# A change to a kernel

A Trainium2 kernel in raw Bass. Each change is traced through the code before it is run; then its result is given, and at the end why.

## The inputs

The reference program's inputs, by name, type and shape:

~~~text
x: float32 [4, 512, 512]
ctx_2048: float32 [4, 64, 512]
mask_BxS2_ik0: int32 [4, 64]
L0_xattn_Wq: float32 [512, 512]
L0_xattn_bq: float32 [512]
L0_xattn_Wk: float32 [512, 512]
L0_xattn_bk: float32 [512]
L0_xattn_Wv: float32 [512, 512]
L0_xattn_bv: float32 [512]
L0_xattn_Wo: float32 [512, 512]
L0_xattn_bo: float32 [512]
L0_xattn_ln_gamma: float32 [512]
L0_xattn_ln_beta: float32 [512]
L0_xattn_residual_scale: float32 []
L0_ffn_router_w: float32 [8, 512]
L0_ffn_down_w: float32 [8, 16, 512]
L0_ffn_up_w: float32 [8, 512, 16]
~~~

## The kernel

This version passes the check below. Parts that the changes do not touch are left out, as marked.

~~~python
from contextlib import ExitStack
import numpy as np
import concourse.bass as bass
from concourse import mybir
ALU = mybir.AluOpType
ACT = mybir.ActivationFunctionType
AX = mybir.AxisListType
F32 = mybir.dt.float32
F32R = mybir.dt.float32r
I32 = mybir.dt.int32
U8 = mybir.dt.uint8
P = 128
NH = 16
E = 8
EPS = 1e-5
RES_SCALE_MAX = 0.3
CLIP = 50.0
LIM = 10000.0
FLT_MAX = float(np.finfo(np.float32).max)
FLT_MIN = float(np.finfo(np.float32).tiny)
R_STEP = ["S0", "S1", "S2", "S3", "q2", "q3", "S4", "S5", "S6", "S7", "Q0", "W0", "W1", "Q1", "U0", "U1", "U2", "U3",
          "W2", "W3"]
R_FIRST = ["S0", "S1", "S2", "S3", "q2", "q3", "V0", "V1", "S4", "S5", "S6", "S7", "Q0", "W0", "W1", "Q1", "W2", "W3"]
R_LAST = ["S0", "S1", "S2", "S3", "q2", "q3", "S4", "S5", "S6", "S7", "W0", "W1", "U0", "W2", "U1", "W3", "U2", "U3", "U0+", "U1+", "U2+", "U3+"]
R_BEFORE = ["K0", "K1", "K2", "K3", "Q0", "Q1"]
T_STEP = ["n0", "n1", "h0", "h1", "h2", "h3", "n2", "n3", "c0", "c1", "a0", "c2", "c3", "a1"]
T_LAST = ["n0", "n1", "n2", "n3", "c0", "c1", "a0", "c2", "c3", "a1", "n0+", "n1+", "n2+", "n3+", "a0+", "a1+"]
V_LAST = ["f0", "v00", "f1", "v01", "v10", "v11", "v20", "f2", "f3", "v21", "v30", "v31", "f0+", "f1+", "f2+", "f3+"]
V_STEP = ["f0", "f1", "v00", "v01", "v10", "v11", "v20", "v21", "f2", "f3", "v30", "v31"]
CHUNK = ["Q0", "Q1", "q2", "q3"]
BEFORE, AFTER = -1, 4
def steps_of(order, first, last):
    parts = {b: list(order) for b in range(AFTER)}
    parts[0] = [u for u in order if u[0] not in first]
    parts[AFTER - 1] = last
    return parts
class Ring:
    def __init__(self, banks, parts, apart=""):
        self.banks = banks
        self.apart = apart
        self.all = [(part + u.count("+"), u.strip("+")) for part in sorted(parts) for u in parts[part]]
    def kind(self, use):
        return use[0] if use[0] in self.apart else ""
    def bank(self, part, use):
        return self.all.index((part, use)) % self.banks
    def count(self, part, use):
        return sum(self.kind(u) == self.kind(use) for _, u in self.all[:self.all.index((part, use)) + 1])
    def freed(self, part, use):
        at = self.all.index((part, use)) - self.banks
        return None if at < 0 else (self.kind(self.all[at][1]), self.count(*self.all[at]))
def build(nc, x, ctx_t, mask_t, wq_t, bq, wk_t, bk, wv_t, bv, wo_t, bo, gamma, beta, rs, router_t, down_t, up_t, out):
    B, S, H = x.shape
    T = ctx_t.shape[1] // B
    HD = H // NH
    EI = up_t.shape[0]
    EXP_I = EI // E
    KC = H // P
    NT = S // P
    NP = NH // 2
    VW = 2 * HD + 2
    FW = EI + E
    SCALE = 1.0 / float(np.sqrt(HD))
    EXP_HI = float(np.exp(np.float64(CLIP)))
    EXP_LO = float(np.exp(np.float64(-CLIP)))
    ONE = 1.0 + 1e-8
    assert T * 2 == P and H % P == 0 and S == NT * P and HD == 32 and NT == 4 and EI == P
    ring_r = Ring(4, {BEFORE: R_BEFORE, 0: R_FIRST, 1: R_STEP, 2: R_STEP, 3: R_LAST}, apart="SU")
    ring_t = Ring(2, {BEFORE: ["h0", "h1", "h2", "h3"], **steps_of(T_STEP, "na", T_LAST)})
    ring_v = Ring(2, {**steps_of(V_STEP, "f", V_LAST)})
    assert B == AFTER
    stack = ExitStack()
    with stack:
        def sb(name, shape, dt=F32):
            return stack.enter_context(nc.sbuf_tensor(name, shape, dt))
        def sem(name):
            return stack.enter_context(nc.semaphore(name))
        def split(name, shape):
            return sb(name + "_hi", shape, F32R), sb(name + "_lo", shape, F32R)
        xs = sb("xs", [P, B * NT, H])
        stage = sb("stage", [P, 2 * KC, H])
        wq_raw, probs = stage[:, 0:KC, :], stage[:, :, :]
        wv_raw, wo_raw = xs[:, 2 * NT:2 * NT + KC, :], xs[:, 3 * NT:3 * NT + KC, :]
        wk = sb("wk", [P, KC, H])
        att, x1n = wk, wk
        hs = sb("hs", [P, KC, H])
        cen = hs
        ctx_sb = stage[:, KC:KC + 2, :].rearrange("p a n -> p (a n)").rearrange("p (k n) -> p k n", k=KC)
        wq_hi, wq_lo = split("wq", [P, KC, H])
        wo_hi, wo_lo = split("wo", [P, KC, H])
        dr_raw = sb("dr_raw", [P, KC, FW])
# ... lines 91 to 96 left out
        dr_hi, dr_lo = dr_hl[:, :, 0, :], dr_hl[:, :, 1, :]
        up_hi, up_lo = split("up", [EI, H])
# ... lines 99 to 110 left out
        hid_lg = hidden[:, NT * EI:NT * (EI + FW)].rearrange("p (t n) -> p t n", t=NT)
# ... lines 112 to 114 left out
        bv_bc, up_raw = hidden[:, 0:H], hidden[:, H:2 * H]
# ... lines 116 to 147 left out
        n_mv = sb("n_mv", [P, NT, 2])
        n_ve = sb("n_ve", [P, NT])
        n_rstd = sb("n_rstd", [P, NT])
        n_bias = sb("n_bias", [P, NT])
        rz = sb("rz", [P, NT, 2, 4, 2])
        lmax = sb("lmax", [P, NT])
        lsub = sb("lsub", [P, NT, E])
# ... lines 155 to 161 left out
        def banks(name, n):
            return [stack.enter_context(nc.psum_tensor(f"{name}{i}", [P, 512], F32)) for i in range(n)]
        ps_r4 = stack.enter_context(nc.psum_tensor("ps_r", [P, 4 * 512], F32))
        ps_r = [ps_r4[:, 512 * k:512 * (k + 1)] for k in range(4)]
        ps_t, ps_v = banks("ps_t", 2), banks("ps_v", 2)
        x0_in, x0b_in, x1_in, x2_in, x3_in, ctx_in, wq_in, wk_in, wv_in, wo_in, ffn_in = [
            sem(n) for n in ("x0_in", "x0b_in", "x1_in", "x2_in", "x3_in", "ctx_in", "wq_in", "wk_in", "wv_in", "wo_in",
                             "ffn_in")]
# ... lines 170 to 173 left out
        s_full, v_full, v_free = sem("s_full"), sem("v_full"), sem("v_free")
# ... lines 175 to 182 left out
        wq_hi_ok, wq_lo_ok, wo_hi_ok, wo_lo_ok, ffn_hi_ok, ffn_lo_ok = [
            sem(n) for n in ("wq_hi_ok", "wq_lo_ok", "wo_hi_ok", "wo_lo_ok", "ffn_hi_ok", "ffn_lo_ok")]
# ... lines 185 to 189 left out
        rz_ok = sem("rz_ok")
        attt_hi_ok = sem("attt_hi_ok")
        xb_ok = sem("xb_ok")
        d_st_ok, d_mv_ok, d_ve_ok, d_rstd_ok, x1_ok = (
            sem("d_st_ok"), sem("d_mv_ok"), sem("d_ve_ok"), sem("d_rstd_ok"), sem("x1_ok"))
        n_st_ok, n_mv_ok, n_ve_ok, n_rstd_ok, x1n_ok, x1t_hi_ok = (
            sem("n_st_ok"), sem("n_mv_ok"), sem("n_ve_ok"), sem("n_rstd_ok"), sem("x1n_ok"), sem("x1t_hi_ok"))
        tanh_ok, cross_ok, lmax_ok, lsub_ok, lexp_ok = (
            sem("tanh_ok"), sem("cross_ok"), sem("lmax_ok"), sem("lsub_ok"), sem("lexp_ok"))
        diff_ok, beats_ok, rank_ok, kept_ok, lsum_ok, lrec_ok, gate_ok, hid_ok, hidg_ok, hidt_hi_ok = [
# ... lines 200 to 202 left out
        def wide(w):
            return w.rearrange("(k p) n -> p k n", p=P)
        x_tiles = x.rearrange("b (t p) h -> p (b t) h", p=P)
        out_tiles = out.rearrange("b (t p) h -> p (b t) h", p=P)
        def rows(v, n):
            return v.rearrange("(a h) -> a h", a=1).broadcast_to([n, H])
        @block.sync
        def _(sp):
            sp.dma_start(xs[:, 0:2, :], x_tiles[:, 0:2, :]).then_inc(x0_in, 16)
            sp.dma_start(xs[:, 2:NT, :], x_tiles[:, 2:NT, :]).then_inc(x0b_in, 16)
            sp.dma_start(ctx_sb[:, :, :], wide(ctx_t)).then_inc(ctx_in, 16)
            sp.dma_start(wk[:, :, :], wide(wk_t)).then_inc(wk_in, 16)
            sp.dma_start(wq_raw[:, :, :], wide(wq_t)).then_inc(wq_in, 16)
            sp.dma_start(wv_raw[:, :, :], wide(wv_t)).then_inc(wv_in, 16)
# ... lines 217 to 229 left out
            def store(bb, done):
                for t in range(NT):
                    sp.wait_ge(done, NT * bb + t + 1 if done is out_ok else t + 1)
                    sp.dma_start(out_tiles[:, bass.ds(NT * bb + t, 1), :],
                                 xs[:, bass.ds(NT * bb + t, 1), :]).then_inc(stored, 16)
# ... lines 235 to 239 left out
        def _(pe):
            def passes(dst, pairs, start=True, stop=True):
                n = len(pairs)
                for i, (w, m) in enumerate(pairs):
                    last = pe.matmul(dst, w, m, start=start and i == 0, stop=stop and i == n - 1)
                return last
            def three(hi_w, lo_w, hi_m, lo_m):
                return [(hi_w, hi_m), (hi_w, lo_m), (lo_w, hi_m)]
            def take(part, use):
                freed = ring_r.freed(part, use)
                if freed:
                    pe.wait_ge(mm_freed[freed[0]], freed[1])
                return ring_r.bank(part, use)
            def take_one(ring, part, use, free):
                freed = ring.freed(part, use)
                if freed:
                    pe.wait_ge(free, freed[1])
                return ring.bank(part, use)
            def transposes(part, use, src):
                bank = ps_t[take_one(ring_t, part, use, t_free)]
                for c in range(len(src)):
                    mmi = pe.transpose(bank[:, c * P:(c + 1) * P], src[c], ident[:, :])
                mmi.then_inc(t_full, 1)
            def chunks(buffer, t):
                return [buffer[:, t, c * P:(c + 1) * P] for c in range(KC)]
            def hs_transpose(part, bb, t):
                pe.wait_ge(hs_ok, NT * bb + t + 1)
                transposes(part, f"h{t}", chunks(hs, t))
            def query(part, m):
                k = take(part, CHUNK[m])
                if m == 0:
                    pe.wait_ge(t_free, ring_t.count(part, "h3"))
                pairs = []
                for c in range(KC):
                    cols = slice(m * P, (m + 1) * P)
                    pairs += three(wq_hi[:, c, cols], wq_lo[:, c, cols], hst_hi[:, :, c, :], hst_lo[:, :, c, :])
                passes(ps_r[k][:, :], pairs).then_inc(mm_full, 1)
            def keys(half):
                for m in range(KC):
                    bank = ps_r[ring_r.bank(BEFORE, f"K{m}")]
                    chunks_in = (2 * half, 2 * half + 1)
                    mmi = passes(bank[:, 0:B * T],
                                 [(wk[:, c, m * P:(m + 1) * P], ctx_clean[:, c, :]) for c in chunks_in],
                                 start=half == 0, stop=half == 1)
                    if half == 1:
                        mmi.then_inc(mm_full, 1)
            def values(j):
                k = take(0, f"V{j}")
                passes(ps_r[k][:, :], [(ctx_clean[:, c, j * P:(j + 1) * P], wv_raw[:, c, :]) for c in range(KC)]
                       ).then_inc(mm_full, 1)
            def scores(b, c):
                uses = [f"S{2 * c + i}" for i in range(2)]
                out = [ps_r[take(b, use)] for use in uses]
                for which, (k_part, q_part) in enumerate(((c, q_hi), (c, q_lo), (KC + c, q_hi))):
                    for i in range(2):
                        r = slice(2 * HD * i, 2 * HD * (i + 1))
                        mmi = pe.matmul(out[i][:, :], kbd[r, k_part, :], q_part[r, c, :],
                                        start=which == 0, stop=which == 2)
                        if which == 2:
                            mmi.then_inc(s_full, 1)
            def weigh(b, t, g):
                k = take_one(ring_v, b, f"v{t}{g}", v_free)
                if t == 0:
                    pe.wait_ge(probs_ok, KC * b + 2 * g + 2)
                for i in range(4):
                    p = 4 * g + i
                    mmi = pe.matmul(ps_v[k][:, i * VW:(i + 1) * VW], probs[:, p, t * P:(t + 1) * P],
                                    vbd[:, b, p, :], start=True, stop=True)
                mmi.then_inc(v_full, 1)
            def att_transpose(b, t):
                pe.wait_ge(v_free, ring_v.count(b, f"v{t}1"))
                transposes(b, f"c{t}", chunks(att, t))
            def project(b, t):
                pe.wait_ge(t_free, ring_t.count(b, f"c{t}"))
                k = take(b, f"W{t}")
                pairs = [(ones_k[:, :], bo_hl[:, :])]
                for c in range(KC):
                    pairs += three(attt_hi[:, t, c, :], attt_lo[:, t, c, :], wo_hi[:, c, :], wo_lo[:, c, :])
                passes(ps_r[k][:, :], pairs).then_inc(mm_full, 1)
            def x1n_transpose(part, bb, t):
                pe.wait_ge(x1n_ok, NT * bb + t + 1)
                transposes(part, f"n{t}", chunks(x1n, t))
            def down(part, tiles):
                for t in tiles:
                    k = take_one(ring_v, part, f"f{t}", v_free)
                    pe.wait_ge(t_free, ring_t.count(part, f"n{t}"))
                    both, cross = ps_v[k][:, 0:2 * FW], ps_v[k][:, FW:2 * FW]
                    for c in range(KC):
                        last = c == KC - 1
                        if last:
                            pe.matmul(cross, x1t_lo[:, t, c, :], dr_hi[:, c, :], start=False, stop=False)
                        mmi = pe.matmul(both, x1t_hi[:, t, c, :], dr_hl[:, c, :, :].rearrange("p a n -> p (a n)"),
                                        start=c == 0, stop=last)
                        if not last:
                            pe.matmul(cross, x1t_lo[:, t, c, :], dr_hi[:, c, :], start=False, stop=False)
                    mmi.then_inc(v_full, 1)
            def hid_transpose(part, bb, j):
                pe.wait_ge(hidg_ok, 2 * bb + j + 1)
                transposes(part, f"a{j}", [hidg[:, 2 * j + i, :] for i in range(2)])
            def up(part, t):
                if t % 2 == 0:
                    pe.wait_ge(t_free, ring_t.count(part, f"a{t // 2}"))
                k = take(part, f"U{t}")
                passes(ps_r[k][:, :], three(hidt_hi[:, t, :], hidt_lo[:, t, :], up_hi[:, :], up_lo[:, :])
                       ).then_inc(u_full, 1)
            def step(b, experts=True):
                pe.wait_ge(kbd_ok, 4 * (b + 1))
                pe.wait_ge(mm_free, ring_r.count(b - 1, "Q0"))
                scores(b, 0)
                pe.wait_ge(mm_free, ring_r.count(b - 1, "Q1"))
                if experts:
                    x1n_transpose(b, b - 1, 0)
                    x1n_transpose(b, b - 1, 1)
                scores(b, 1)
                query(b, 2)
                query(b, 3)
# ... lines 356 to 365 left out
                hs_transpose(b, b + 1, 0)
                hs_transpose(b, b + 1, 1)
                if not experts:
                    pe.wait_ge(mm_free, ring_r.count(0, "V1"))
                weigh(b, 0, 0)
                weigh(b, 0, 1)
                hs_transpose(b, b + 1, 2)
                hs_transpose(b, b + 1, 3)
                weigh(b, 1, 0)
                weigh(b, 1, 1)
                if experts:
                    x1n_transpose(b, b - 1, 2)
                    x1n_transpose(b, b - 1, 3)
                query(b, 0)
                att_transpose(b, 0)
                att_transpose(b, 1)
# ... lines 382 to 404 left out
            def last_step(b):
                pe.wait_ge(kbd_ok, 4 * (b + 1))
                pe.wait_ge(mm_free, ring_r.count(b - 1, "Q0"))
                scores(b, 0)
                pe.wait_ge(mm_free, ring_r.count(b - 1, "Q1"))
                x1n_transpose(b, b - 1, 0)
                scores(b, 1)
                query(b, 2)
                query(b, 3)
                pe.wait_ge(mm_free, ring_r.count(b, "q2"))
                scores(b, 2)
                x1n_transpose(b, b - 1, 1)
                down(b, (0,))
                pe.wait_ge(mm_free, ring_r.count(b, "q3"))
                scores(b, 3)
                weigh(b, 0, 0)
                x1n_transpose(b, b - 1, 2)
                down(b, (1,))
                weigh(b, 0, 1)
                weigh(b, 1, 0)
                weigh(b, 1, 1)
                x1n_transpose(b, b - 1, 3)
                att_transpose(b, 0)
                weigh(b, 2, 0)
                down(b, (2,))
                down(b, (3,))
                att_transpose(b, 1)
                weigh(b, 2, 1)
                project(b, 0)
                hid_transpose(b, b - 1, 0)
                weigh(b, 3, 0)
                att_transpose(b, 2)
                weigh(b, 3, 1)
                project(b, 1)
                up(b, 0)
                att_transpose(b, 3)
                project(b, 2)
                up(b, 1)
                hid_transpose(b, b - 1, 1)
                project(b, 3)
                x1n_transpose(AFTER, b, 0)
                x1n_transpose(AFTER, b, 1)
                down(AFTER, (0,))
                up(b, 2)
                down(AFTER, (1,))
                x1n_transpose(AFTER, b, 2)
                up(b, 3)
                x1n_transpose(AFTER, b, 3)
                down(AFTER, (2,))
                hid_transpose(AFTER, b, 0)
                down(AFTER, (3,))
                up(AFTER, 0)
                up(AFTER, 1)
                hid_transpose(AFTER, b, 1)
                up(AFTER, 2)
                up(AFTER, 3)
# ... lines 461 to 481 left out
        def _(act):
            def hi(part, use, dst, done):
                act.wait_ge(t_full, ring_t.count(part, use))
                c = dst.shape[1]
                act.copy(dst, ps_t[ring_t.bank(part, use)][:, 0:c * P].rearrange("p (c n) -> p c n", c=c)
                         ).then_inc(done, 1)
            def hs_norm(bb, t):
                if bb == 0:
                    act.wait_ge(ln_rstd_ok, 3 * (t // 2) + 3)
                else:
                    act.wait_ge(ln_rstd_ok, 6 + 3 * bb)
                if bb >= 2:
                    act.wait_ge(x1_ok, NT * (bb - 2) + t + 1)
                tile = NT * bb + t
                act.activation(hs[:, t, :], xs[:, bass.ds(tile, 1), :], ACT.Identity,
                               bias=ln_bias[:, bass.ds(tile, 1)], scale=ln_rstd[:, bass.ds(tile, 1)]
                               ).then_inc(hs_ok, 1)
            def x1_norm(bb, t):
                act.wait_ge(n_rstd_ok, 2 * (NT * bb + t + 1))
                act.activation(x1n[:, t, :], xs[:, NT * bb + t, :], ACT.Identity, bias=n_bias[:, t:t + 1],
                               scale=n_rstd[:, t:t + 1]).then_inc(x1n_ok, 1)
            def query_hi(part, m):
                act.wait_ge(mm_full, ring_r.count(part, CHUNK[m]))
                act.activation(q_hi[:, m, :], ps_r[ring_r.bank(part, CHUNK[m])][:, :], ACT.Identity,
                               bias=bq_sb[:, m:m + 1]).then_inc(q_hi_ok, 1)
            def key_hi(m):
                act.wait_ge(mm_full, ring_r.count(BEFORE, f"K{m}"))
                act.activation(k_hl[:, 0, m, :], ps_r[ring_r.bank(BEFORE, f"K{m}")][:, 0:B * T], ACT.Identity,
                               bias=bk_sb[:, m:m + 1]).then_inc(k_hi_ok, 1)
            def exp_scores(b, c):
                k = ring_r.bank(b, f"S{2 * c}")
                act.wait_ge(s_full, NP * b + 2 * c + 2)
                act.activation(probs[:, 2 * c:2 * c + 2, :],
                               ps_r4[:, 512 * k:512 * (k + 2)].rearrange("p (c n) -> p c n", c=2), ACT.Exp, scale=SCALE
                               ).then_inc(exp_ok, 2)
            def hs_hi(part, t):
                hi(part, f"h{t}", hst_hi[:, t, :, :], hst_hi_ok)
            def att_hi(b, t):
                hi(b, f"c{t}", attt_hi[:, t, :, :], attt_hi_ok)
            def x1_hi(part, t):
                hi(part, f"n{t}", x1t_hi[:, t, :, :], x1t_hi_ok)
            def hid_hi(part, j):
                hi(part, f"a{j}", hidt_hi[:, 2 * j:2 * j + 2, :], hidt_hi_ok)
            def hidden_tanh(part, j):
                act.wait_ge(v_free, ring_v.count(part, f"f{2 * j + 1}"))
                act.activation(hid_tanh[:, 2 * j:2 * j + 2, :], hid[:, 2 * j:2 * j + 2, :], ACT.Tanh, scale=0.5
                               ).then_inc(tanh_ok, 1)
            def exp_logits(bb, j):
                act.wait_ge(lsub_ok, 2 * bb + j + 1)
                act.activation(lexp[:, 2 * j:2 * j + 2, :], lsub[:, 2 * j:2 * j + 2, :], ACT.Exp).then_inc(lexp_ok, 1)
            def key_blocks(bb):
                cols = bass.ts(bb, T)
                for h in range(4):
                    r = slice(HD * h, HD * (h + 1))
                    act.copy(kbd[r, :, T * (h % 2):T * (h % 2) + T],
                             k_hl[r, :, :, cols].rearrange("p a c n -> p (a c) n")).then_inc(kbd_ok, 1)
            def cross(part, tiles):
                for t in tiles:
                    act.wait_ge(v_full, ring_v.count(part, f"f{t}"))
                    act.copy(hid_lg[:, t, :], ps_v[ring_v.bank(part, f"f{t}")][:, FW:2 * FW]).then_inc(cross_ok, 1)
            def take_up(part, bb, t):
                act.wait_ge(u_full, ring_r.count(part, f"U{t}"))
                if bb:
                    act.wait_ge(out_ok, NT * (bb - 1) + t + 1)
                act.copy(up_out[:, t, :], ps_r[ring_r.bank(part, f"U{t}")][:, :]).then_inc(u_free, 1)
            def step(b, experts=True):
                exp_scores(b, 0)
# ... lines 549 to 560 left out
                query_hi(b, 3)
                if not experts:
                    act.wait_ge(ffn_in, 48)
                    act.copy(dr_hi[:, :, :], dr_raw[:, :, :]).then_inc(ffn_hi_ok, 1)
                    act.copy(up_hi[:, :], up_raw[:, :]).then_inc(ffn_hi_ok, 1)
                hs_norm(b + 1, 0)
                hs_norm(b + 1, 1)
# ... lines 568 to 577 left out
                if experts:
                    hidden_tanh(b, 0)
                    exp_logits(b - 1, 0)
                    x1_norm(b - 1, 2)
                    x1_norm(b - 1, 3)
                    x1_hi(b, 2)
                    x1_hi(b, 3)
                query_hi(b, 0)
                att_hi(b, 0)
                att_hi(b, 1)
                act.wait_ge(s_full, NP * b + NP)
                key_blocks(b + 1)
                if experts:
                    cross(b, (2, 3))
                    hid_hi(b, 0)
                    hidden_tanh(b, 1)
# ... lines 594 to 598 left out
                    hid_hi(b, 1)
                    for t in range(NT):
                        take_up(b, b - 1, t)
                x1_norm(b, 0)
                x1_norm(b, 1)
            def last_step(b):
                exp_scores(b, 0)
                x1_hi(b, 0)
                exp_scores(b, 1)
                query_hi(b, 2)
                query_hi(b, 3)
                exp_scores(b, 2)
                x1_hi(b, 1)
                cross(b, (0,))
                x1_norm(b - 1, 2)
                exp_scores(b, 3)
                x1_hi(b, 2)
                cross(b, (1,))
                x1_norm(b - 1, 3)
                hidden_tanh(b, 0)
                x1_hi(b, 3)
                att_hi(b, 0)
                cross(b, (2,))
                cross(b, (3,))
                att_hi(b, 1)
                exp_logits(b - 1, 0)
                hid_hi(b, 0)
                hidden_tanh(b, 1)
                att_hi(b, 2)
                x1_norm(b, 0)
                take_up(b, b - 1, 0)
                att_hi(b, 3)
                exp_logits(b - 1, 1)
                hid_hi(b, 1)
                x1_hi(AFTER, 0)
                x1_norm(b, 1)
                x1_hi(AFTER, 1)
                cross(AFTER, (0,))
                take_up(b, b - 1, 1)
                x1_norm(b, 2)
                cross(AFTER, (1,))
                x1_hi(AFTER, 2)
                hidden_tanh(AFTER, 0)
                exp_logits(b, 0)
                x1_norm(b, 3)
                x1_hi(AFTER, 3)
                take_up(b, b - 1, 2)
                cross(AFTER, (2,))
                take_up(b, b - 1, 3)
                hid_hi(AFTER, 0)
                cross(AFTER, (3,))
                hidden_tanh(AFTER, 1)
                exp_logits(b, 1)
                hid_hi(AFTER, 1)
            def wo_high(c):
                act.copy(wo_hi[:, c, :], wo_raw[:, c, :]).then_inc(wo_hi_ok, 1)
            act.wait_ge(rs_step, 1)
            act.activation(act_first[:, :], act_first[:, :], ACT.Exp)
            act.dma_start(bk_sb[:, :], bk).then_inc(bqk_in, 16)
            act.dma_start(bq_sb[:, :], bq).then_inc(bqk_in, 16)
            for half in range(2):
                act.dma_start(mask_sb[half * T:(half + 1) * T, :], mask_t).then_inc(mask_in, 16)
            act.dma_start(rs_raw[:, :], rs.broadcast_to([P, 1])).then_inc(rs_bo_in, 16)
            act.dma_start(bo_raw[0:1, :], rows(bo, 1)).then_inc(rs_bo_in, 16)
            act.dma_start(bo_raw[32:33, :], rows(bo, 1)).then_inc(rs_bo_in, 16)
# ... lines 664 to 687 left out
        def _(dve):
            def hold(semaphore, value):
                dve.wait_ge(semaphore, value)
                dve.nop(nofuse=True)
            def ln_stats(tiles):
                for t in tiles:
                    dve.bn_stats(ln_st[:, t, :], xs[:, t, :]).then_inc(ln_st_ok, 1)
                for t in tiles:
                    dve.wait_ge(ln_st_ok, t + 1)
                    dve.bn_aggr(ln_mv[:, t, :], ln_st[:, t, :]).then_inc(ln_mv_ok, 1)
            def lo(part, use, dst, hi_part, hi_ok, n):
                dve.wait_ge(hi_ok, n)
                c = dst.shape[1]
                src = ps_t[ring_t.bank(part, use)][:, 0:c * P].rearrange("p (c n) -> p c n", c=c)
                dve.tensor_tensor(dst, src, hi_part.bitcast(F32), ALU.subtract).then_inc(t_free, 1)
            def hs_lo(part, bb, t):
                lo(part, f"h{t}", hst_lo[:, t, :, :], hst_hi[:, t, :, :], hst_hi_ok, NT * bb + t + 1)
            def att_lo(b, t):
                lo(b, f"c{t}", attt_lo[:, t, :, :], attt_hi[:, t, :, :], attt_hi_ok, NT * b + t + 1)
            def x1_lo(part, bb, t):
                lo(part, f"n{t}", x1t_lo[:, t, :, :], x1t_hi[:, t, :, :], x1t_hi_ok, NT * bb + t + 1)
            def hid_lo(part, bb, j):
                ts = slice(2 * j, 2 * j + 2)
                lo(part, f"a{j}", hidt_lo[:, ts, :], hidt_hi[:, ts, :], hidt_hi_ok, 2 * bb + j + 1)
            def query_lo(part, bb, m):
                dve.wait_ge(q_hi_ok, KC * bb + m + 1)
                dve.scalar_tensor_tensor(q_lo[:, m, :], ps_r[ring_r.bank(part, CHUNK[m])][:, :], bq_sb[:, m:m + 1],
                                         q_hi[:, m, :].bitcast(F32), ALU.add, ALU.subtract).then_inc(mm_free, 1)
            def key_lo(m):
                dve.wait_ge(k_hi_ok, m + 1)
                dve.scalar_tensor_tensor(k_hl[:, 1, m, :], ps_r[ring_r.bank(BEFORE, f"K{m}")][:, 0:B * T],
                                         bk_sb[:, m:m + 1], k_hl[:, 0, m, :].bitcast(F32), ALU.add, ALU.subtract
                                         ).then_inc(mm_free, 1)
# ... lines 721 to 730 left out
                            dve.wait_ge(v_ok, 3 * (j + 1))
                        dve.tensor_tensor(vbd[rows_out, 2 * j + i, :, s * HD:(s + 1) * HD], src, bias, ALU.add
                                          ).then_inc(mm_free if final else v_ok, 1)
            def clip(b, c):
                ps = slice(2 * c, 2 * c + 2)
                dve.wait_ge(exp_ok, NP * b + 2 * c + 2)
                dve.tensor_scalar(probs[:, ps, :], probs[:, ps, :], EXP_LO, exp_max[:, b:b + 1], ALU.max, ALU.min
                                  ).then_inc(probs_ok, 1)
            def normalise(b, halves):
                def values_of(half):
                    return ps_v[ring_v.bank(b, f"v{half}")][:, 0:4 * VW].rearrange("p (n w) -> p n w", n=4)
                def reciprocals(half):
                    t, g = int(half[0]), int(half[1])
                    dve.wait_ge(v_full, ring_v.count(b, f"v{half}"))
                    dve.reciprocal(rz[:, t, g, :, :], values_of(half)[:, :, 2 * HD:VW]).then_inc(rz_ok, 1)
                def product(half):
                    t, g = int(half[0]), int(half[1])
                    order = [u[1:] for u in V_STEP if u[0] == "v"]
                    dve.wait_ge(rz_ok, 2 * NT * b + order.index(half) + 1)
                    dve.tensor_tensor(att[:, t, 4 * 2 * HD * g:4 * 2 * HD * (g + 1)].rearrange(
                                          "p (n s d) -> p n s d", n=4, s=2),
                                      values_of(half)[:, :, 0:2 * HD].rearrange("p n (s d) -> p n s d", s=2),
                                      rz[:, t, g, :, :].unsqueeze(3).broadcast_to([P, 4, 2, HD]), ALU.mult
                                      ).then_inc(v_free, 1)
                reciprocals(halves[0])
                for half, following in zip(halves, halves[1:]):
# ... lines 757 to 759 left out
            def centre(b, tiles):
# ... lines 761 to 768 left out
                for t in tiles:
                    dve.wait_ge(d_mv_ok, n[t])
                    dve.scalar_tensor_tensor(cen[:, t, :], bank[t][:, :], d_mv[:, t, 0:1], gamma_rs[:, :],
                                             ALU.subtract, ALU.mult).then_inc(mm_free, 1)
            def residual(bb, tiles, centred):
                n = {t: NT * bb + t + 1 for t in tiles}
                x_tile = {t: xs[:, NT * bb + t, :] for t in tiles}
                dve.wait_ge(xb_ok, NT * bb + NT)
                for t in tiles:
                    dve.wait_ge(mm_free, centred[t])
                    dve.wait_ge(d_rstd_ok, n[t])
                    dve.scalar_tensor_tensor(x_tile[t], cen[:, t, :], d_rstd[:, t:t + 1], x_tile[t], ALU.mult, ALU.add
                                             ).then_inc(x1_ok, 1)
                for t in tiles:
                    hold(x1_ok, n[t])
                    dve.bn_stats(n_st[:, t, :], x_tile[t]).then_inc(n_st_ok, 1)
                for t in tiles:
                    hold(n_st_ok, n[t])
                    dve.bn_aggr(n_mv[:, t, :], n_st[:, t, :]).then_inc(n_mv_ok, 1)
            def add_cross(part, bb, tiles):
                for t in tiles:
                    bank = ps_v[ring_v.bank(part, f"f{t}")]
                    dve.wait_ge(cross_ok, NT * bb + t + 1)
                    dve.tensor_tensor(hid_lg[:, t, :], bank[:, 0:FW], hid_lg[:, t, :], ALU.add).then_inc(v_free, 1)
            def largest(part, bb, j):
                n, ts = 2 * bb + j + 1, slice(2 * j, 2 * j + 2)
                dve.wait_ge(v_free, ring_v.count(part, f"f{2 * j + 1}"))
                dve.tensor_reduce(lmax[:, ts], lg[:, ts, :], AX.X, ALU.max).then_inc(lmax_ok, 1)
                dve.wait_ge(lmax_ok, n)
                dve.tensor_tensor(lsub[:, ts, :], lg[:, ts, :], lmax[:, ts].unsqueeze(2).broadcast_to([P, 2, E]),
                                  ALU.subtract).then_inc(lsub_ok, 1)
            def router(part, bb, j):
                add_cross(part, bb, (2 * j, 2 * j + 1))
                largest(part, bb, j)
# ... lines 803 to 831 left out
            def finish(t):
                dve.wait_ge(u_full, ring_r.count(AFTER, f"U{t}"))
                xt = xs[:, NT * (B - 1) + t, :]
                dve.tensor_tensor(xt, ps_r[ring_r.bank(AFTER, f"U{t}")][:, :], xt, ALU.add).then_inc(last_ok, 1)
            def tile_residual(b, t):
                residual(b, (t,), {t: ring_r.count(b, f"W{t}")})
            def last_residual(part):
                residual(part - 1, (2, 3), {t: ring_r.count(part - 1, f"W{t}") for t in (2, 3)})
            def step(b, experts=True):
# ... lines 841 to 859 left out
                    router(b, b - 1, 0)
                clip(b, 3)
                if not experts:
                    dve.wait_ge(gamma_in, 16)
                    dve.tensor_scalar(gamma_rs[:, :], gamma_bc[:, :], rs_sb[:, :], None, ALU.mult).then_inc(rs_step, 1)
                hs_lo(b, b + 1, 0)
                hs_lo(b, b + 1, 1)
# ... lines 867 to 964 left out
            def wq_low(c):
                dve.wait_ge(wq_hi_ok, c + 1)
                dve.tensor_tensor(wq_lo[:, c, :], wq_raw[:, c, :], wq_hi[:, c, :].bitcast(F32), ALU.subtract
                                  ).then_inc(wq_lo_ok, 1)
            def clean(half):
                cs, n = slice(2 * half, 2 * half + 2), 4 * half
                dve.tensor_scalar(ctx_finite[:, cs, :], ctx_sb[:, cs, :], 0.0, 0.0, ALU.mult, ALU.is_equal
                                  ).then_inc(ctx_part, 1)
                dve.tensor_scalar(ctx_lim[:, cs, :], ctx_sb[:, cs, :], -LIM, LIM, ALU.max, ALU.min
                                  ).then_inc(ctx_part, 1)
                dve.tensor_tensor(ctx_notnan[:, cs, :], ctx_sb[:, cs, :], ctx_sb[:, cs, :], ALU.is_equal
                                  ).then_inc(ctx_part, 1)
                dve.wait_ge(ctx_part, n + 3)
                dve.copy_predicated(ctx_clean[:, cs, :], ctx_notnan[:, cs, :], ctx_lim[:, cs, :]).then_inc(ctx_part, 1)
                dve.wait_ge(ctx_part, n + 4)
                dve.copy_predicated(ctx_clean[:, cs, :], ctx_finite[:, cs, :], ctx_sb[:, cs, :]).then_inc(ctx_ok, 1)
# ... lines 981 to 1021 left out
        def _(pool):
# ... lines 1023 to 1035 left out
            def add_beta(bb):
                for t in range(NT):
                    xt = xs[:, NT * bb + t, :]
                    pool.tensor_tensor(xt, xt, beta_bc[:, :], ALU.add).then_inc(xb_ok, 1)
            def residual_powers(bb, tiles):
                for t in tiles:
                    n = NT * bb + t + 1
                    pool.wait_ge(d_mv_ok, n)
                    pool.tensor_scalar(d_ve[:, t:t + 1], d_mv[:, t, 1:2], rs_sq[:, :], EPS, ALU.mult, ALU.add
                                       ).then_inc(d_ve_ok, 1)
                    pool.wait_ge(d_ve_ok, n)
                    pool.tensor_tensor(d_rstd[:, t:t + 1], d_ve[:, t:t + 1], minus_half[:, 0:1], ALU.pow
                                       ).then_inc(d_rstd_ok, 1)
            def x1_powers(bb, tiles):
                for t in tiles:
                    n = NT * bb + t + 1
                    pool.wait_ge(n_mv_ok, n)
                    pool.tensor_scalar(n_ve[:, t:t + 1], n_mv[:, t, 1:2], 1.0, EPS, ALU.mult, ALU.add
                                       ).then_inc(n_ve_ok, 1)
                    pool.wait_ge(n_ve_ok, n)
                    pool.tensor_tensor(n_rstd[:, t:t + 1], n_ve[:, t:t + 1], minus_half[:, 0:1], ALU.pow
                                       ).then_inc(n_rstd_ok, 1)
                    pool.wait_ge(n_rstd_ok, 2 * n - 1)
                    pool.tensor_scalar(n_bias[:, t:t + 1], n_mv[:, t, 0:1], n_rstd[:, t:t + 1], -1.0, ALU.mult, ALU.mult
                                       ).then_inc(n_rstd_ok, 1)
            def add_up(bb, t):
                pool.wait_ge(u_free, NT * bb + t + 1)
                xt = xs[:, NT * bb + t, :]
                pool.tensor_tensor(xt, up_out[:, t, :], xt, ALU.add).then_inc(out_ok, 1)
            def rivals(part, bb, j):
                ts = slice(2 * j, 2 * j + 2)
                mine = lg[:, ts, :].unsqueeze(3).broadcast_to([P, 2, E, E])
                other = lg[:, ts, :].unsqueeze(2).broadcast_to([P, 2, E, E])
                pool.wait_ge(v_free, ring_v.count(part, f"f{2 * j + 1}"))
                pool.tensor_tensor(diff[:, ts, :, :], other, mine, ALU.subtract).then_inc(diff_ok, 1)
            def step(b, experts=True):
                if experts:
                    x1_powers(b - 1, (2, 3))
# ... lines 1074 to 1093 left out
            def last_step(b):
                x1_powers(b - 1, (2,))
                x1_powers(b - 1, (3,))
                rivals(b, b - 1, 0)
                residual_powers(b, (0,))
                rivals(b, b - 1, 1)
                x1_powers(b, (0,))
                residual_powers(b, (1,))
                residual_powers(b, (2,))
                x1_powers(b, (1,))
                residual_powers(b, (3,))
                add_up(b - 1, 0)
                x1_powers(b, (2,))
                add_up(b - 1, 1)
                x1_powers(b, (3,))
                rivals(AFTER, b, 0)
                add_up(b - 1, 2)
                rivals(AFTER, b, 1)
                add_up(b - 1, 3)
            pool.memset(ctx_clean[:, :, :], 0.0).then_inc(zeroed, 1)
            pool.memset(ident[:, :], 0.0).then_inc(zeroed, 1)
            pool.memset(least[:, :, :], -FLT_MIN).then_inc(zeroed, 1)
            pool.wait_ge(zeroed, 3)
            pool.affine_select(out=ident[:, :], in_=ident[:, :], compare_op=ALU.not_equal, fill=1.0, base=0,
                               pattern=[[-1, P]], channel_multiplier=1).then_inc(ident_ok, 1)
# ... lines 1119 to 1139 left out
                pool.wait_ge(wo_hi_ok, c + 1)
                pool.tensor_tensor(wo_lo[:, c, :], wo_raw[:, c, :], wo_hi[:, c, :].bitcast(F32), ALU.subtract
                                   ).then_inc(wo_lo_ok, 1)
            pool.wait_ge(ffn_in, 48)
            pool.wait_ge(ffn_hi_ok, 1)
            pool.tensor_tensor(dr_lo[:, :, :], dr_raw[:, :, :], dr_hi[:, :, :].bitcast(F32), ALU.subtract
                               ).then_inc(ffn_lo_ok, 1)
            pool.wait_ge(ffn_hi_ok, 2)
            pool.tensor_tensor(up_lo[:, :], up_raw[:, :], up_hi[:, :].bitcast(F32), ALU.subtract
                               ).then_inc(ffn_lo_ok, 1)
            pool.wait_ge(beta_in, 16)
            pool.wait_ge(hs_ok, NT)
# ... lines 1152 to 1157 left out
def _transposed(a):
    return np.ascontiguousarray(np.swapaxes(a, -1, -2))
def kernel(x, ctx_2048, mask_BxS2_ik0, L0_xattn_Wq, L0_xattn_bq, L0_xattn_Wk, L0_xattn_bk, L0_xattn_Wv, L0_xattn_bv,
# ... lines 1161 to 1165 left out
    H = x.shape[-1]
# ... lines 1167 to 1186 left out
    args = [nc.dram_tensor(n, v.shape, mybir.dt.from_np(v.dtype), kind="ExternalInput").ap() for n, v in arrays.items()]
    args.append(nc.dram_tensor("out", x.shape, mybir.dt.float32, kind="ExternalOutput").ap())
# ... lines 1189 to 1192 left out
~~~

## The check

Each version is built for the chip and then run in the instruction-level simulator with its race detector on. The run must end, and the outputs must be finite and agree with the reference within bounds. A version can fail by a data race, a semaphore race, a deadlock, NaN or inf, wrong values, a read of memory that it has not written, or a refusal by the build. The simulator fills memory that was never written with NaN and refuses most reads of bytes that still belong to an earlier tile.

## Change 1, to the kernel above

~~~diff
--- before.py
+++ after.py
@@ -26,6 +26,7 @@
 T_STEP = ["n0", "n1", "h0", "h1", "h2", "h3", "n2", "n3", "c0", "c1", "a0", "c2", "c3", "a1"]
 T_LAST = ["n0", "n1", "n2", "n3", "c0", "c1", "a0", "c2", "c3", "a1", "n0+", "n1+", "n2+", "n3+", "a0+", "a1+"]
 V_LAST = ["f0", "v00", "f1", "v01", "v10", "v11", "v20", "f2", "f3", "v21", "v30", "v31", "f0+", "f1+", "f2+", "f3+"]
+V_FIRST = ["m0", "v00", "v01", "v10", "v11", "v20", "v21", "v30", "v31"]
 V_STEP = ["f0", "f1", "v00", "v01", "v10", "v11", "v20", "v21", "f2", "f3", "v30", "v31"]
 CHUNK = ["Q0", "Q1", "q2", "q3"]
 BEFORE, AFTER = -1, 4
@@ -66,7 +67,7 @@
     assert T * 2 == P and H % P == 0 and S == NT * P and HD == 32 and NT == 4 and EI == P
     ring_r = Ring(4, {BEFORE: R_BEFORE, 0: R_FIRST, 1: R_STEP, 2: R_STEP, 3: R_LAST}, apart="SU")
     ring_t = Ring(2, {BEFORE: ["h0", "h1", "h2", "h3"], **steps_of(T_STEP, "na", T_LAST)})
-    ring_v = Ring(2, {**steps_of(V_STEP, "f", V_LAST)})
+    ring_v = Ring(2, {**steps_of(V_STEP, "f", V_LAST), 0: V_FIRST})
     assert B == AFTER
     stack = ExitStack()
     with stack:
@@ -81,7 +82,7 @@
         wq_raw, probs = stage[:, 0:KC, :], stage[:, :, :]
         wv_raw, wo_raw = xs[:, 2 * NT:2 * NT + KC, :], xs[:, 3 * NT:3 * NT + KC, :]
         wk = sb("wk", [P, KC, H])
-        att, x1n = wk, wk
+        att = wk
         hs = sb("hs", [P, KC, H])
         cen = hs
         ctx_sb = stage[:, KC:KC + 2, :].rearrange("p a n -> p (a n)").rearrange("p (k n) -> p k n", k=KC)
@@ -148,7 +149,7 @@
         n_mv = sb("n_mv", [P, NT, 2])
         n_ve = sb("n_ve", [P, NT])
         n_rstd = sb("n_rstd", [P, NT])
-        n_bias = sb("n_bias", [P, NT])
+        average = sb("average", [P, P])
         rz = sb("rz", [P, NT, 2, 4, 2])
         lmax = sb("lmax", [P, NT])
         lsub = sb("lsub", [P, NT, E])
@@ -190,10 +191,11 @@
         rz_ok = sem("rz_ok")
         attt_hi_ok = sem("attt_hi_ok")
         xb_ok = sem("xb_ok")
+        average_ok = sem("average_ok")
         d_st_ok, d_mv_ok, d_ve_ok, d_rstd_ok, x1_ok = (
             sem("d_st_ok"), sem("d_mv_ok"), sem("d_ve_ok"), sem("d_rstd_ok"), sem("x1_ok"))
-        n_st_ok, n_mv_ok, n_ve_ok, n_rstd_ok, x1n_ok, x1t_hi_ok = (
-            sem("n_st_ok"), sem("n_mv_ok"), sem("n_ve_ok"), sem("n_rstd_ok"), sem("x1n_ok"), sem("x1t_hi_ok"))
+        n_st_ok, n_mv_ok, n_ve_ok, n_rstd_ok, x1t_hi_ok = (
+            sem("n_st_ok"), sem("n_mv_ok"), sem("n_ve_ok"), sem("n_rstd_ok"), sem("x1t_hi_ok"))
         tanh_ok, cross_ok, lmax_ok, lsub_ok, lexp_ok = (
             sem("tanh_ok"), sem("cross_ok"), sem("lmax_ok"), sem("lsub_ok"), sem("lexp_ok"))
         diff_ok, beats_ok, rank_ok, kept_ok, lsum_ok, lrec_ok, gate_ok, hid_ok, hidg_ok, hidt_hi_ok = [
@@ -316,9 +318,14 @@
                 for c in range(KC):
                     pairs += three(attt_hi[:, t, c, :], attt_lo[:, t, c, :], wo_hi[:, c, :], wo_lo[:, c, :])
                 passes(ps_r[k][:, :], pairs).then_inc(mm_full, 1)
-            def x1n_transpose(part, bb, t):
-                pe.wait_ge(x1n_ok, NT * bb + t + 1)
-                transposes(part, f"n{t}", chunks(x1n, t))
+            def x1_transpose(part, bb, t):
+                pe.wait_ge(x1_ok, NT * bb + t + 1)
+                transposes(part, f"n{t}", chunks(xs, NT * bb + t))
+            def expert_means():
+                k = take_one(ring_v, 0, "m0", v_free)
+                pe.wait_ge(average_ok, 1)
+                pe.wait_ge(ffn_in, 48)
+                passes(ps_v[k][:, 0:FW], [(average[:, :], dr_raw[:, c, :]) for c in range(KC)]).then_inc(v_full, 1)
             def down(part, tiles):
                 for t in tiles:
                     k = take_one(ring_v, part, f"f{t}", v_free)
@@ -348,8 +355,8 @@
                 scores(b, 0)
                 pe.wait_ge(mm_free, ring_r.count(b - 1, "Q1"))
                 if experts:
-                    x1n_transpose(b, b - 1, 0)
-                    x1n_transpose(b, b - 1, 1)
+                    x1_transpose(b, b - 1, 0)
+                    x1_transpose(b, b - 1, 1)
                 scores(b, 1)
                 query(b, 2)
                 query(b, 3)
@@ -366,6 +373,7 @@
                 hs_transpose(b, b + 1, 0)
                 hs_transpose(b, b + 1, 1)
                 if not experts:
+                    expert_means()
                     pe.wait_ge(mm_free, ring_r.count(0, "V1"))
                 weigh(b, 0, 0)
                 weigh(b, 0, 1)
@@ -374,8 +382,8 @@
                 weigh(b, 1, 0)
                 weigh(b, 1, 1)
                 if experts:
-                    x1n_transpose(b, b - 1, 2)
-                    x1n_transpose(b, b - 1, 3)
+                    x1_transpose(b, b - 1, 2)
+                    x1_transpose(b, b - 1, 3)
                 query(b, 0)
                 att_transpose(b, 0)
                 att_transpose(b, 1)
@@ -407,23 +415,23 @@
                 pe.wait_ge(mm_free, ring_r.count(b - 1, "Q0"))
                 scores(b, 0)
                 pe.wait_ge(mm_free, ring_r.count(b - 1, "Q1"))
-                x1n_transpose(b, b - 1, 0)
+                x1_transpose(b, b - 1, 0)
                 scores(b, 1)
                 query(b, 2)
                 query(b, 3)
                 pe.wait_ge(mm_free, ring_r.count(b, "q2"))
                 scores(b, 2)
-                x1n_transpose(b, b - 1, 1)
+                x1_transpose(b, b - 1, 1)
                 down(b, (0,))
                 pe.wait_ge(mm_free, ring_r.count(b, "q3"))
                 scores(b, 3)
                 weigh(b, 0, 0)
-                x1n_transpose(b, b - 1, 2)
+                x1_transpose(b, b - 1, 2)
                 down(b, (1,))
                 weigh(b, 0, 1)
                 weigh(b, 1, 0)
                 weigh(b, 1, 1)
-                x1n_transpose(b, b - 1, 3)
+                x1_transpose(b, b - 1, 3)
                 att_transpose(b, 0)
                 weigh(b, 2, 0)
                 down(b, (2,))
@@ -442,14 +450,14 @@
                 up(b, 1)
                 hid_transpose(b, b - 1, 1)
                 project(b, 3)
-                x1n_transpose(AFTER, b, 0)
-                x1n_transpose(AFTER, b, 1)
+                x1_transpose(AFTER, b, 0)
+                x1_transpose(AFTER, b, 1)
                 down(AFTER, (0,))
                 up(b, 2)
                 down(AFTER, (1,))
-                x1n_transpose(AFTER, b, 2)
+                x1_transpose(AFTER, b, 2)
                 up(b, 3)
-                x1n_transpose(AFTER, b, 3)
+                x1_transpose(AFTER, b, 3)
                 down(AFTER, (2,))
                 hid_transpose(AFTER, b, 0)
                 down(AFTER, (3,))
@@ -496,10 +504,6 @@
                 act.activation(hs[:, t, :], xs[:, bass.ds(tile, 1), :], ACT.Identity,
                                bias=ln_bias[:, bass.ds(tile, 1)], scale=ln_rstd[:, bass.ds(tile, 1)]
                                ).then_inc(hs_ok, 1)
-            def x1_norm(bb, t):
-                act.wait_ge(n_rstd_ok, 2 * (NT * bb + t + 1))
-                act.activation(x1n[:, t, :], xs[:, NT * bb + t, :], ACT.Identity, bias=n_bias[:, t:t + 1],
-                               scale=n_rstd[:, t:t + 1]).then_inc(x1n_ok, 1)
             def query_hi(part, m):
                 act.wait_ge(mm_full, ring_r.count(part, CHUNK[m]))
                 act.activation(q_hi[:, m, :], ps_r[ring_r.bank(part, CHUNK[m])][:, :], ACT.Identity,
@@ -538,7 +542,9 @@
             def cross(part, tiles):
                 for t in tiles:
                     act.wait_ge(v_full, ring_v.count(part, f"f{t}"))
-                    act.copy(hid_lg[:, t, :], ps_v[ring_v.bank(part, f"f{t}")][:, FW:2 * FW]).then_inc(cross_ok, 1)
+                    act.wait_ge(n_rstd_ok, NT * (part - 1) + t + 1)
+                    act.activation(hid_lg[:, t, :], ps_v[ring_v.bank(part, f"f{t}")][:, FW:2 * FW], ACT.Identity,
+                                   scale=n_rstd[:, t:t + 1]).then_inc(cross_ok, 1)
             def take_up(part, bb, t):
                 act.wait_ge(u_full, ring_r.count(part, f"U{t}"))
                 if bb:
@@ -561,7 +567,6 @@
                 query_hi(b, 3)
                 if not experts:
                     act.wait_ge(ffn_in, 48)
-                    act.copy(dr_hi[:, :, :], dr_raw[:, :, :]).then_inc(ffn_hi_ok, 1)
                     act.copy(up_hi[:, :], up_raw[:, :]).then_inc(ffn_hi_ok, 1)
                 hs_norm(b + 1, 0)
                 hs_norm(b + 1, 1)
@@ -578,8 +583,6 @@
                 if experts:
                     hidden_tanh(b, 0)
                     exp_logits(b - 1, 0)
-                    x1_norm(b - 1, 2)
-                    x1_norm(b - 1, 3)
                     x1_hi(b, 2)
                     x1_hi(b, 3)
                 query_hi(b, 0)
@@ -587,6 +590,9 @@
                 att_hi(b, 1)
                 act.wait_ge(s_full, NP * b + NP)
                 key_blocks(b + 1)
+                if not experts:
+                    act.wait_ge(v_free, ring_v.count(0, "m0"))
+                    act.copy(dr_hi[:, :, :], dr_raw[:, :, :]).then_inc(ffn_hi_ok, 1)
                 if experts:
                     cross(b, (2, 3))
                     hid_hi(b, 0)
@@ -599,8 +605,6 @@
                     hid_hi(b, 1)
                     for t in range(NT):
                         take_up(b, b - 1, t)
-                x1_norm(b, 0)
-                x1_norm(b, 1)
             def last_step(b):
                 exp_scores(b, 0)
                 x1_hi(b, 0)
@@ -610,11 +614,9 @@
                 exp_scores(b, 2)
                 x1_hi(b, 1)
                 cross(b, (0,))
-                x1_norm(b - 1, 2)
                 exp_scores(b, 3)
                 x1_hi(b, 2)
                 cross(b, (1,))
-                x1_norm(b - 1, 3)
                 hidden_tanh(b, 0)
                 x1_hi(b, 3)
                 att_hi(b, 0)
@@ -625,22 +627,18 @@
                 hid_hi(b, 0)
                 hidden_tanh(b, 1)
                 att_hi(b, 2)
-                x1_norm(b, 0)
                 take_up(b, b - 1, 0)
                 att_hi(b, 3)
                 exp_logits(b - 1, 1)
                 hid_hi(b, 1)
                 x1_hi(AFTER, 0)
-                x1_norm(b, 1)
                 x1_hi(AFTER, 1)
                 cross(AFTER, (0,))
                 take_up(b, b - 1, 1)
-                x1_norm(b, 2)
                 cross(AFTER, (1,))
                 x1_hi(AFTER, 2)
                 hidden_tanh(AFTER, 0)
                 exp_logits(b, 0)
-                x1_norm(b, 3)
                 x1_hi(AFTER, 3)
                 take_up(b, b - 1, 2)
                 cross(AFTER, (2,))
@@ -731,6 +729,11 @@
                             dve.wait_ge(v_ok, 3 * (j + 1))
                         dve.tensor_tensor(vbd[rows_out, 2 * j + i, :, s * HD:(s + 1) * HD], src, bias, ALU.add
                                           ).then_inc(mm_free if final else v_ok, 1)
+            def centre_experts():
+                dve.wait_ge(v_full, ring_v.count(0, "m0"))
+                dve.tensor_tensor(dr_raw[:, :, :], dr_raw[:, :, :],
+                                  ps_v[ring_v.bank(0, "m0")][:, 0:FW].unsqueeze(1).broadcast_to([P, KC, FW]),
+                                  ALU.subtract).then_inc(v_free, 1)
             def clip(b, c):
                 ps = slice(2 * c, 2 * c + 2)
                 dve.wait_ge(exp_ok, NP * b + 2 * c + 2)
@@ -789,7 +792,8 @@
                 for t in tiles:
                     bank = ps_v[ring_v.bank(part, f"f{t}")]
                     dve.wait_ge(cross_ok, NT * bb + t + 1)
-                    dve.tensor_tensor(hid_lg[:, t, :], bank[:, 0:FW], hid_lg[:, t, :], ALU.add).then_inc(v_free, 1)
+                    dve.scalar_tensor_tensor(hid_lg[:, t, :], bank[:, 0:FW], n_rstd[:, t:t + 1], hid_lg[:, t, :],
+                                             ALU.mult, ALU.add).then_inc(v_free, 1)
             def largest(part, bb, j):
                 n, ts = 2 * bb + j + 1, slice(2 * j, 2 * j + 2)
                 dve.wait_ge(v_free, ring_v.count(part, f"f{2 * j + 1}"))
@@ -860,6 +864,7 @@
                     router(b, b - 1, 0)
                 clip(b, 3)
                 if not experts:
+                    centre_experts()
                     dve.wait_ge(gamma_in, 16)
                     dve.tensor_scalar(gamma_rs[:, :], gamma_bc[:, :], rs_sb[:, :], None, ALU.mult).then_inc(rs_step, 1)
                 hs_lo(b, b + 1, 0)
@@ -1055,9 +1060,6 @@
                     pool.wait_ge(n_ve_ok, n)
                     pool.tensor_tensor(n_rstd[:, t:t + 1], n_ve[:, t:t + 1], minus_half[:, 0:1], ALU.pow
                                        ).then_inc(n_rstd_ok, 1)
-                    pool.wait_ge(n_rstd_ok, 2 * n - 1)
-                    pool.tensor_scalar(n_bias[:, t:t + 1], n_mv[:, t, 0:1], n_rstd[:, t:t + 1], -1.0, ALU.mult, ALU.mult
-                                       ).then_inc(n_rstd_ok, 1)
             def add_up(bb, t):
                 pool.wait_ge(u_free, NT * bb + t + 1)
                 xt = xs[:, NT * bb + t, :]
@@ -1112,6 +1114,7 @@
                 add_up(b - 1, 3)
             pool.memset(ctx_clean[:, :, :], 0.0).then_inc(zeroed, 1)
             pool.memset(ident[:, :], 0.0).then_inc(zeroed, 1)
+            pool.memset(average[:, :], 1.0 / H).then_inc(average_ok, 1)
             pool.memset(least[:, :, :], -FLT_MIN).then_inc(zeroed, 1)
             pool.wait_ge(zeroed, 3)
             pool.affine_select(out=ident[:, :], in_=ident[:, :], compare_op=ALU.not_equal, fill=1.0, base=0,
@@ -1140,12 +1143,11 @@
                 pool.wait_ge(wo_hi_ok, c + 1)
                 pool.tensor_tensor(wo_lo[:, c, :], wo_raw[:, c, :], wo_hi[:, c, :].bitcast(F32), ALU.subtract
                                    ).then_inc(wo_lo_ok, 1)
-            pool.wait_ge(ffn_in, 48)
             pool.wait_ge(ffn_hi_ok, 1)
-            pool.tensor_tensor(dr_lo[:, :, :], dr_raw[:, :, :], dr_hi[:, :, :].bitcast(F32), ALU.subtract
+            pool.tensor_tensor(up_lo[:, :], up_raw[:, :], up_hi[:, :].bitcast(F32), ALU.subtract
                                ).then_inc(ffn_lo_ok, 1)
             pool.wait_ge(ffn_hi_ok, 2)
-            pool.tensor_tensor(up_lo[:, :], up_raw[:, :], up_hi[:, :].bitcast(F32), ALU.subtract
+            pool.tensor_tensor(dr_lo[:, :, :], dr_raw[:, :, :], dr_hi[:, :, :].bitcast(F32), ALU.subtract
                                ).then_inc(ffn_lo_ok, 1)
             pool.wait_ge(beta_in, 16)
             pool.wait_ge(hs_ok, NT)
~~~

### Trace

1. Hunks in order.
 - `V_FIRST` is new, with use `m0`; `ring_v` part 0 becomes 9 uses, not 8.
 - `x1n` is dropped; `att = wk` stays.
 - `n_bias` [P,4] becomes `average` [P,P].
 - Semaphores: `average_ok` is added and `x1n_ok` removed.
 - PE: `x1_transpose` reads `xs` after `x1_ok`; `expert_means` writes `ps_v`. Call sites are renamed.
 - ACT: `x1_norm` is gone, `cross` scales by `n_rstd`, and the `dr_hi` copy moves after `key_blocks(b + 1)`.
 - DVE: `centre_experts` updates `dr_raw` in place; `add_cross` multiplies by `n_rstd`.
 - Pool: the `n_bias` op is gone, `average` gets a memset, and `up_lo` now precedes `dr_lo`.

2. Values. The old form was (x − mean)·rstd·W. `expert_means` gives, on every output row, the sum over all 512 rows of `dr_raw` times 1/H, hence the column mean of W. `centre_experts` subtracts it, so x·(W − mean W) equals (x − mean x)·W. `cross` scales the second half by rstd, and `add_cross` adds first half times rstd. Both halves are scaled exactly once. The hi/lo split is relative, so unnormalised x1 costs nothing notable.

3. Ring arithmetic. Part 0 in `ring_v.all`: m0 index 0 (bank 0), v00 index 1 (bank 1), v01 index 2 (bank 0), v31 index 8 (bank 0); part 1 f0 is index 9, bank 1. Is v01 held until the mean is consumed? `freed(0,"v01")` is count 1, and `centre_experts` makes `v_free` 1. For v10, index 3, the wait is 2, met by the first product. Every user calls `ring_v.bank` and `ring_v.count`, so the parity shift is uniform. `product` uses `order.index(half)` for `rz_ok`, from `V_STEP` filtered on "v", and m0 does not increment `rz_ok`. The counts agree, provided normalise(0) follows `centre_experts` on DVE; some lines of `step` are left out.

4. New operands. `average` and `dr_raw` are both F32; output [128,136] fits a bank. `centre_experts` has one PSUM input, and its destination equals its first source element for element. `add_cross` has PSUM in0, an SBUF scalar and SBUF in1, all from partition 0. ACT Identity with a [P,1] scale is the form `hs_norm` already used. The ScalarE page says such cheap functions sit in every table set. The declared SBUF sizes grow by 512−16 bytes a partition, since `x1n` was an alias.

5. First writers. `average`: the Pool memset increments `average_ok`, and PE waits for 1. `dr_raw`: PE waits `ffn_in` 48, the full count. `dr_hi`: ACT waits `v_free` ≥ 1, so it copies centred weights. `dr_lo`: Pool waits `ffn_hi_ok` 2, and ACT's second increment is the `dr_hi` copy. `up_lo` waits 1, the `up_hi` copy, which itself follows `ffn_in` 48. The swapped Pool order matches the swapped ACT order.

6. `ffn_lo_ok`: the first increment now means `up_lo`, the second `dr_lo`. Could PE wait for only 1 before `down`? That wait is left out. `up_raw` is `hidden[:, 512:1024]` and `hid_lg` starts at `hidden[:, 512]`, so in the passing version the first `cross` write had to be ordered after the Pool read of `up_raw`, the second increment there. That makes a wait for 2 ahead of `down` the likely reading, though no printed line shows it.

7. `n_rstd` lives longer: batch b−1's column t is read by `cross(b,t)` and `add_cross`, and rewritten by `x1_powers(b,(t,))`. In Pool `last_step`, `rivals(b, b - 1, 1)` waits `v_free` at f3 before `x1_powers(b, (0,))`. `v_free` reaches that only after DVE's adds for f0 to f3, each behind `cross_ok`. So both readers are done. `x1_powers(b - 1, (2,))` writes batch 2's columns after step 2's rivals; Pool `step` is partly left out there.

8. `n_rstd_ok` counts. Pool now adds 1 per tile: tile 0 of batch 0 gives 1, tile 3 of batch 3 gives 16. `cross(1,0)` waits 1, `cross(3,(2,))` waits 11, `cross(AFTER,(3,))` waits 16. DVE reads `n_rstd` after `cross_ok`, which ACT raises after that wait, so the order carries over.

9. Deadlock at the tail. `cross(AFTER,(0,))` needs 13: Pool gets there after rivals on batch 2, whose crosses precede it on ACT. `cross(AFTER,(1,))` needs 14, after which Pool needs `take_up(b,b-1,0)`, already issued. For 15, Pool passes `add_up(b-1,0)`; for 16, `add_up(b-1,1)`, and `take_up(b,b-1,1)` stands before `cross(AFTER,(1,))`. `rivals(AFTER,b,0)` comes after 16. No cycle.

10. Deadlock in step 0. Pool stalls on `ffn_hi_ok` 2 until ACT passes `hs_norm(1,·)`, `att_hi(0,1)` and `key_blocks(1)`. `project(0,0)` needs `wo_lo`, which Pool finished before. `xb_ok` is needed only by residual, after projection. `hs_norm(1,·)` waits `ln_rstd_ok` 9; if batch 1's power ran on Pool after the ffn block there would be a cycle, but `ln_power` and its calls are left out. On DVE, `centre_experts` waits PE behind two batch-1 transposes, and the following `hs_lo(b, b + 1, 0)` waited on the first of those transposes already. The second depends on `hs_norm(1,1)`, with its bank freed by BEFORE h3, so it needs no later DVE work.

11. Removed blocks. `x1_norm` carried waits on `n_rstd_ok`. `xs` is now read by PE: x1 is written before `x1_ok` NT·bb+t+1, and `add_up` overwrites it only after `u_free`, behind `up`, which PE issues after those transposes; matmuls complete in program order per the Trainium skill's TensorE page. `finish` follows `u_full` likewise. `n_mv[t]` is rewritten by DVE only after `add_cross` of the earlier batch, hence after Pool's read. `att` no longer shares `wk` with `x1n`, which only loosens constraints. `x1t_hi[t]` is rewritten by ACT after its earlier `cross` saw `v_full`.

12. Weighing. No printed line breaks. The riskiest new access is the longer-lived `n_rstd`, closed by `pool.wait_ge(v_free, ring_v.count(part, f"f{2 * j + 1}"))` in `rivals`. Residual doubt sits on the unseen `ffn_lo_ok` wait and the place of batch 1's `ln_power`, the latter a possible hang. The forecast is a pass.

Verdict before the run: it passes the check (chance of passing: 75 in 100).

### Result

The version passed the check.

## Why change 1 passed

A near version deadlocked:

~~~text
DeadlockException: Deadlock detected!
simulate(): machine quiescent with 30 timeline(s) still parked — deadlock:
  core 0 I-1554: parked on SemWait { wait: SyncWait { sync_type: semaphore, id: 120, ant_name: Some("t_full"), wait_mode: sem_ge_imm, wait_value: Some(7), wait_reg: None }, receive_overhead_ns: 8 }
  core 0 I-1979: parked on SemWait { wait: SyncWait { sync_type: semaphore, id: 123, ant_name: Some("v_full"), wait_mode: sem_ge_imm, wait_value: Some(3), wait_reg: None }, receive_overhead_ns: 7 }
[cut]
~~~

From that version to this one:

~~~diff
--- before.py
+++ after.py
@@ -192,5 +192,5 @@
         attt_hi_ok = sem("attt_hi_ok")
         xb_ok = sem("xb_ok")
-        average_ok, ffn_centred = sem("average_ok"), sem("ffn_centred")
+        average_ok = sem("average_ok")
         d_st_ok, d_mv_ok, d_ve_ok, d_rstd_ok, x1_ok = (
             sem("d_st_ok"), sem("d_mv_ok"), sem("d_ve_ok"), sem("d_rstd_ok"), sem("x1_ok"))
@@ -592,5 +592,5 @@
                 key_blocks(b + 1)
                 if not experts:
-                    act.wait_ge(ffn_centred, 1)
+                    act.wait_ge(v_free, ring_v.count(0, "m0"))
                     act.copy(dr_hi[:, :, :], dr_raw[:, :, :]).then_inc(ffn_hi_ok, 1)
                 if experts:
@@ -734,7 +734,5 @@
                 dve.tensor_tensor(dr_raw[:, :, :], dr_raw[:, :, :],
                                   ps_v[ring_v.bank(0, "m0")][:, 0:FW].unsqueeze(1).broadcast_to([P, KC, FW]),
-                                  ALU.subtract).then_inc(ffn_centred, 1)
-                dve.wait_ge(ffn_centred, 1)
-                dve.nop(nofuse=True)
+                                  ALU.subtract).then_inc(v_free, 1)
             def clip(b, c):
                 ps = slice(2 * c, 2 * c + 2)
~~~

Adding `m0` to `V_FIRST` makes every `ring_v` count include one more filling and one more freeing. The easiest break is a filling whose freeing is counted but never signalled.

`m0` is use 0, in bank 0; `v00` is use 1, in bank 1; `v01` is use 2, in bank 0 again. So `weigh(0,0,1)` waits `v_free` ≥ 1, the freeing of `m0`. `centre_experts` reads that bank and ends with `).then_inc(v_free, 1)`, which meets the wait and also releases ACT's `dr_hi` copy.

The near version sent that increment to `ffn_centred`, so `v_free` stayed 0. PE would stop before `v01`. The message shows a wait for `v_full` 3, which is `v01` after `m0` and `v00`. It is likely DVE's reciprocal of `v01`, standing before the product of `v00` that would have raised `v_free`; that loop's body is left out. The wait for `t_full` 7 fits batch 1's `h2` transpose, which PE issues after `weigh(b, 0, 1)`: four `h` uses before, then `h0`, `h1`, `h2`.

The deciding rule is the code's own: `freed` and `count` assume one `v_free` increment per use. The two waits that the message prints fit it; PE's own wait for `v_free` is not among them. The pass is a simulator result only; a chip run is not run.

The trace in hindsight. Step 3 decided it: "`freed(0,"v01")` is count 1, and `centre_experts` makes `v_free` 1" is the very link the near version lacked. Recounted, `v10` at index 3 waits 2, and part 1's `f0` at index 9 takes bank 1, as stated. Step 12 named `n_rstd` as the riskiest access instead of this freeing; its waits of 1, 11 and 16 recount correctly.

Step 3's DVE order rested on left-out lines, as did step 6 (`ffn_lo_ok`) and step 10 (`ln_power`). The pass settles that no hang arises from batch 1's `ln_power`, and that the checker met no race on `dr_lo`; it does not show the text of the unseen waits.

To carry over. When a change adds a use to a counted buffer ring with one free semaphore, as `ring_v` has, check that its last reader increments that semaphore exactly once, because the waits of later uses count it.
